# A change to a kernel

A Trainium2 kernel in raw Bass. Each change is traced through the code before it is run; then its result is given, and at the end why.

## The inputs

From the reference program:

~~~python
kernel_name = 'mk_macaron_d4_jaxref_r8_d0d5e8'
~~~

The reference program's inputs, by name, type and shape:

~~~text
L0_attn_src: float32 [16, 256, 128]
L0_attn_Wq: float32 [128, 128]
L0_attn_bq: float32 [128]
L0_attn_Wk: float32 [128, 128]
L0_attn_bk: float32 [128]
L0_attn_Wv: float32 [128, 128]
L0_attn_bv: float32 [128]
L0_attn_Wo: float32 [128, 128]
L0_attn_bo: float32 [128]
L0_ffn_wg: float32 [64, 128]
L0_ffn_shared_w1: float32 [768, 128]
L0_ffn_shared_w2: float32 [128, 384]
L0_ffn_expert_w1: float32 [64, 768, 128]
L0_ffn_expert_w2: float32 [64, 128, 384]
L1_attn_in_W: float32 [128, 128]
L1_attn_in_b: float32 [128]
L1_attn_log_dt: float32 [128]
L1_attn_C: float32 [128, 32, 2]
L1_attn_log_A_real: float32 [128, 32]
L1_attn_A_imag: float32 [128, 32]
L1_attn_D_skip: float32 [128]
L1_attn_glu_W: float32 [256, 128]
L1_attn_glu_b: float32 [256]
L1_attn_out_W: float32 [128, 128]
L1_attn_out_b: float32 [128]
L1_ffn_U1: float32 [128, 32]
L1_ffn_V1: float32 [32, 512]
L1_ffn_b1: float32 [512]
L1_ffn_U2: float32 [512, 32]
L1_ffn_V2: float32 [32, 128]
L1_ffn_b2: float32 [128]
L2_attn_Wq: float32 [128, 128]
L2_attn_Wk: float32 [128, 128]
L2_attn_Wv: float32 [128, 128]
L2_attn_Wo: float32 [128, 128]
L2_attn_global_token_indices: int32 [16]
L2_ffn_W1: float32 [512, 128]
L2_ffn_b1: float32 [512]
L2_ffn_W2: float32 [128, 512]
L2_ffn_b2: float32 [128]
L3_attn_ln_w: float32 [128]
L3_attn_ln_b: float32 [128]
L3_attn_in_proj_w: float32 [512, 128]
L3_attn_conv_w: float32 [256, 1, 4]
L3_attn_conv_b: float32 [256]
L3_attn_x_proj_w: float32 [40, 256]
L3_attn_dt_proj_w: float32 [256, 8]
L3_attn_dt_proj_b: float32 [256]
L3_attn_A_log: float32 [256, 16]
L3_attn_D: float32 [256]
L3_attn_out_proj_w: float32 [128, 256]
L3_ffn_qw: float32 [128, 128]
L3_ffn_qb: float32 [128]
L3_ffn_kw: float32 [128, 32]
L3_ffn_kb: float32 [32]
L3_ffn_vw: float32 [128, 32]
L3_ffn_vb: float32 [32]
L3_ffn_ow: float32 [128, 128]
L3_ffn_ob: float32 [128]
L3_ffn_gate_w: float32 [128, 8]
L3_ffn_w1: float32 [8, 128, 256]
L3_ffn_w2: float32 [8, 256, 128]
L3_ffn_norm1_w: float32 [128]
L3_ffn_norm2_w: float32 [128]
~~~

## The kernel

This version passes the check below. Parts that the changes do not touch are left out, as marked.

~~~python
from contextlib import ExitStack
import concourse.bass as bass
from concourse import mybir
F32 = mybir.dt.float32
BF16 = mybir.dt.bfloat16
U32 = mybir.dt.uint32
I32 = mybir.dt.int32
ALU = mybir.AluOpType
ACT = mybir.ActivationFunctionType
AX_X = mybir.AxisListType.X
P = 128
D = 128
TOKENS = 4096
SEQ = 256
TILES = TOKENS // P
TPG = 4
GROUPS = TILES // TPG
GT = TPG * P
LN_EPS = 1e-5
RMS_EPS = 1e-6
SUB = 80
DUMPS = 4
CHUNK = 20
# ... lines 24 to 29 stand in the diff
        self.nc, self.name, self.ctx, self.sems = nc, name, ExitStack(), []
    def __enter__(self):
        return self
    def __exit__(self, *e):
        self.ctx.__exit__(*e)
        if Phase.left is not self.sems:
            Phase.left = Phase.left + self.sems
    def sb(self, name, shape, dt=F32):
        return self.ctx.enter_context(self.nc.sbuf_tensor(f"{self.name}_{name}", shape, dt))
    def bank(self, name, dt=F32):
        return self.ctx.enter_context(self.nc.psum_tensor(f"{self.name}_{name}", [P, 512], dt))
    def sem(self, name):
        self.sems.append(self.nc.alloc_semaphore(f"{self.name}_{name}"))
        return self.sems[-1]
# ... lines 44 to 48 left out
def ahead(eng, n, unroll, front, body):
    front(0, 0, 0)
    def steps(i, last):
# ... lines 52 to 57 left out
    steps(0, False)
    if n // unroll > 2:
        with eng.Fori(1, n // unroll - 1) as i:
            steps(i, False)
    steps(n // unroll - 1, True)
def stream(eng, n, unroll, step):
    def steps(i, last):
# ... lines 65 to 70 left out
    steps(0, False)
    if n // unroll > 2:
        with eng.Fori(1, n // unroll - 1) as i:
            steps(i, False)
    steps(n // unroll - 1, True)
# ... lines 76 to 81 left out
def tiles4(x, g):
    return x[:, bass.ds(TPG * g, TPG), :]
# ... lines 84 to 88 left out
class Rsqrt:
# ... lines 90 to 94 left out
    def dve(self, v, src, k, scale, eps):
# ... lines 96 to 101 left out
        nc.vector.tensor_scalar(self.y[:, :].bitcast(I32), self.t[:, :].bitcast(I32), -1.0, float(0x5F3759DF),
# ... lines 103 to 131 left out
def weave(eng, n, unroll, group):
    def steps(i, last):
# ... lines 134 to 142 left out
class Front:
    def __init__(self, ph, c, x, rows=None, perm=None, norm=True, scale=None, bias=None, bank=None, at_once=False, late=False):
# ... lines 145 to 185 left out
    def dve_stats(self, v, k):
        nc = self.nc
        n = self.n
        for t in range(n):
            nc.vector.bn_stats(self.st[:, t:t + 1, :], self.x[:, bass.ds(n * k + t, 1), :]).then_inc(self.stats, 1)
# ... lines 191 to 195 left out
    def dve_rows(self, v, k, p, free=None):
# ... lines 197 to 207 left out
        for t in range(TPG):
            if not self.at_once:
                s, rs = slice(t, t + 1), self.rsqrt.y[:, t:t + 1]
            else:
                s = bass.ds(TPG * k + t, 1)
                rs = self.parts[0].y[:, t:t + 1] if first(k) else self.parts[1].y[:, bass.ds(TPG * (k - 1) + t, 1)]
            nc.vector.tensor_scalar(self.xn[p][:, t:t + 1, 0:D], self.x[:, bass.ds(TPG * k + t, 1), :],
                                    self.mv[:, s, 0:1].rearrange("p t o -> p (t o)"), rs, ALU.subtract,
# ... lines 216 to 244 left out
def setup(nc, c, w):
    with Phase(nc, "setup") as ph:
# ... lines 247 to 249 left out
        di = ph.sb("di", [P, CHUNK], I32)
        pi, pf = ph.sb("pi", [P, 1], I32), ph.sb("pf", [P, 1])
        blank_made, block_of = ph.sem("blank_made"), ph.sem("block_of")
# ... lines 253 to 258 left out
        def _(g):
# ... lines 260 to 272 left out
            nc.gpsimd.iota(di[:, :], pattern=[[1, CHUNK]], base=TOKENS, channel_multiplier=0).then_inc(made, 1)
        @block.vector
        def _(v):
            for E in (64, 8):
                nc.vector.memset(c.blank[E][:, :, :], 0.0).then_inc(blank_made, 1)
            nc.vector.memset(c.nil[:, :], 0.0).then_inc(blank_made, 1)
            v.wait_ge(made, 10)
            nc.vector.tensor_scalar(pi[:, :], ti[:, 0:1], 15, None, ALU.bitwise_and).then_inc(block_of, 1)
            v.wait_ge(block_of, 1)
# ... lines 282 to 290 stand in the diff
            nc.vector.tensor_copy(c.ones_b[:, :], c.ones[:, :]).then_inc(out, 1)
def add_output(nc, c, v, ob, o_done, o_free, k):
    v.wait_ge(o_done, k + 1)
    nc.vector.scalar_tensor_tensor(
        out=tiles4(c.x, k), in0=ob[:, :].rearrange("p (t d) -> p t d", t=TPG), scalar=0.5,
        in1=tiles4(c.x, k), op0=ALU.mult, op1=ALU.add).then_inc(o_free, 1)
def lowrank_ffn(nc, c, name, w):
    with Phase(nc, name) as ph:
        R = 32
        def pair(n, shape):
            return [ph.sb(f"{n}{i}", shape) for i in range(2)]
        u1, v1 = ph.sb("u1", [P, R]), ph.sb("v1", [P, P])
        u2, v2 = ph.sb("u2", [P, 4, R]), ph.sb("v2", [P, D])
# ... lines 304 to 323 left out
        def _(g):
            def add_bias(k):
                g.wait_ge(fr.rows_ready, TPG * (k + 1))
                nc.gpsimd.tensor_tensor(tiles4(c.x, k), tiles4(c.x, k), b2[:, :].unsqueeze(1).to_broadcast([P, TPG, D]),
# ... lines 328 to 374 left out
        def _(pe):
            pe.wait_ge(weights, 96)
            def times_u1(k):
# ... lines 378 to 380 left out
                for j in range(4):
                    m = nc.tensor.matmul(pb[R * j:R * j + R, :], u1[:, :], fr.xnT[k % 2][:, :], start=True, stop=True,
                                         tile_position=(0, R * j), skip_group_check=True)
                m.then_inc(p_done, 1)
            def hidden(k):
# ... lines 386 to 388 left out
                for f in range(4):
                    m = nc.tensor.matmul(hb[f][:, :], v1[R * f:R * f + R, :], pT[k % 2][R * f:R * f + R, :], start=True,
                                         stop=True, tile_position=(R * f, 0))
# ... lines 392 to 543 left out
class FullAttention:
    NB, SUBS, LEAD, NX = 16, 8, 14, 7
    DK = 8
    def __init__(self, ph, c, wq, wk, wv, wo, bq=None, bk=None, bv=None, bo=None, addend=None, kept=None):
        def ring(name, n, shape, dt=F32):
            return [ph.sb(f"{name}{i}", shape, dt) for i in range(n)]
        self.nc, self.c, self.ph = ph.nc, c, ph
        self.wq, self.wk, self.wv, self.wo, self.bq, self.bk, self.bv, self.bo = wq, wk, wv, wo, bq, bk, bv, bo
        self.addend, self.kept = addend, kept
# ... lines 553 to 566 left out
        self.on, self.oT = ph.sb("on", [P, T]), ph.sb("oT", [P, T])
# ... lines 568 to 572 left out
        (self.made, self.stats, self.moments, self.shift_ready, self.rows, self.xb_ready, self.turned, self.xnT_ready, self.qk_done,
         self.qkT_ready, self.qk_in, self.v_done, self.v_ready) = (
            ph.sem(s) for s in ("made", "stats", "moments", "shift_ready", "rows", "xb_ready", "turned", "xnT_ready", "qk_done",
# ... lines 576 to 582 left out
    def steps(self):
# ... lines 584 to 606 left out
    def pool_residual(self, g, n):
        if n >= self.NX:
            g.wait_ge(self.finished, n - self.NX + 1)
        g.wait_ge(self.rows, 2 * (n + 1))
# ... lines 611 to 663 left out
    QK_IN, MX_IN = 80, 16
# ... lines 665 to 680 left out
    def dve_rows(self, v, n):
# ... lines 682 to 687 left out
        for t in range(2):
            at = 2 * n + t - 2 * part
            self.nc.vector.tensor_scalar(self.xn[n % 2][:, t, :], self.c.x[:, 2 * n + t, :],
                                         self.mv[:, 2 * n + t, 0:1], self.ln[part].y[:, at:at + 1], ALU.subtract,
                                         ALU.mult).then_inc(self.rows, 1)
# ... lines 693 to 728 left out
    def dve_divide(self, v, n):
        v.wait_ge(self.t_done, n + 1)
        rows = self.pb[:, :].rearrange("p (a c) -> p a c", c=32)
        self.nc.vector.reciprocal(self.rz[:, :, :], rows[:, :, 16:18]).then_inc(self.rz_ready, 1)
# ... lines 733 to 767 left out
    def act_normal(self, a, n):
# ... lines 769 to 772 left out
        for t in range(2):
            at = 2 * n + t - 2 * part
            self.nc.scalar.activation(self.xn[n % 2][:, t, :], self.c.x[:, 2 * n + t, :], ACT.Identity,
                                      bias=self.shift[:, 2 * n + t:2 * n + t + 1],
                                      scale=self.ln[part].y[:, at:at + 1]).then_inc(self.rows, 1)
# ... lines 778 to 848 left out
    def pe_rows(self, pe, n):
        pe.wait_ge(self.rows, 2 * (n + 1))
# ... lines 851 to 899 left out
    def pe_scores(self, pe, sp, q, k):
# ... lines 901 to 906 left out
        rows = slice(32 * i, 32 * i + 32)
# ... lines 908 to 912 left out
    def pe_probs(self, pe, e, q, k):
# ... lines 914 to 922 left out
        rows = slice(32 * i, 32 * i + 32)
# ... lines 924 to 976 left out
class StateKernel:
# ... lines 978 to 990 left out
        self.dr, self.di = ph.sb("dr", [P, N]), ph.sb("di", [P, N])
# ... lines 992 to 1024 left out
    def steps(self, v):
        V, N, M, PI, MAGIC = self.nc.vector, self.N, self.M, self.PI, self.MAGIC
        argr, argi, turns, mag, sn, cs = self.argr, self.argi, self.turns, self.mag, self.sn, self.cs
        nr, ni, tr, ti, den, t0, cr, ci = self.nr, self.ni, self.tr, self.ti, self.den, self.t0, self.cr, self.ci
        ar, ai, dr, di, dt, pr, pi, pt = self.ar, self.ai, self.dr, self.di, self.dt, self.pr, self.pi, self.pt
        big, big2, kk, mf = self.big, self.big2, self.kk, self.mf
        done = [0]
        def link(ins):
            done[0] += 1
            ins.then_inc(self.step, 1)
            v.wait_ge(self.step, done[0])
# ... lines 1036 to 1060 left out
        link(V.scalar_tensor_tensor(out=turns[:, :, :], in0=argi[:, :, :], scalar=-1.0, in1=argi[:, :, :],
                                    op0=ALU.mult, op1=ALU.min))
# ... lines 1063 to 1125 left out
class BlockAttention:
    NB, DK, B = 16, 16, 64
    QK_IN, MX_IN, RING = 80, 16, 5
    def __init__(self, ph, c, wq, wk, wv, wo, bq, bk, bv, bo):
# ... lines 1130 to 1144 left out
        self.on, self.oT = ph.sb("on", [P, T]), ph.sb("oT", [P, T])
# ... lines 1146 to 1148 left out
        (self.made, self.stats, self.moments, self.rows, self.xb_ready, self.turned, self.xnT_ready, self.qk_done,
         self.qkT_ready, self.v_done, self.v_ready) = (
            ph.sem(s) for s in ("made", "stats", "moments", "rows", "xb_ready", "turned", "xnT_ready", "qk_done",
# ... lines 1152 to 1174 left out
    def pool_residual(self, g, n):
        g.wait_ge(self.rows, 2 * (n + 1))
# ... lines 1177 to 1185 left out
    def sp(self, sp):
        for b in range(-4, self.NB):
            n = b + 4
            if self.real(n):
# ... lines 1190 to 1192 left out
                if n >= self.RING:
                    sp.wait_ge(self.e_done, n - self.RING + 1)
# ... lines 1195 to 1198 left out
                sp.dma_start(self.qk[n % self.RING][16:P:32, :, 0, :], self.none[:, :]).then_inc(self.qk_in[n % 2], 16)
# ... lines 1200 to 1214 left out
    def dve_rows(self, v, n):
# ... lines 1216 to 1219 left out
        for t in range(2):
            at = 2 * n + t - 2 * part
            self.nc.vector.tensor_scalar(self.xn[n % 2][:, t, :], self.c.x[:, 2 * n + t, :],
                                         self.mv[:, 2 * n + t, 0:1], self.ln[part].y[:, at:at + 1], ALU.subtract,
                                         ALU.mult).then_inc(self.rows, 1)
# ... lines 1225 to 1232 left out
    def dve_divide(self, v, n):
        v.wait_ge(self.t_done, n + 1)
        rows = self.pb[:, :].rearrange("p (a c) -> p a c", c=32)
        self.nc.vector.reciprocal(self.rz[:, :], rows[:, :, 16]).then_inc(self.rz_ready, 1)
# ... lines 1237 to 1242 left out
    def dve_values(self, v, n):
# ... lines 1244 to 1246 left out
        if n >= self.RING:
            v.wait_ge(self.pv_done, n - self.RING + 1)
# ... lines 1249 to 1334 left out
    def pe_rows(self, pe, n):
        pe.wait_ge(self.rows, 2 * (n + 1))
# ... lines 1337 to 1341 left out
    def pe_strips(self, n, which):
        B = self.B
# ... lines 1344 to 1402 left out
    def pe_weigh(self, pe, n):
        B = self.B
# ... lines 1405 to 1408 left out
        for t in range(2):
            for s in range(2):
                for i in range(4):
                    for k in range(2):
                        rows, at = slice(B * k, B * k + B), (2 * t + s) * B
                        m = self.nc.tensor.matmul(
                            self.acc[k][32 * i:32 * i + 32, at:at + B],
                            self.va[n % self.RING][rows, t, 4 * s + i, :], self.pT[n % 2][rows, i, at:at + B],
# ... lines 1417 to 1446 left out
def block_attention(nc, c, name, w):
    with Phase(nc, name) as ph:
# ... lines 1449 to 1452 left out
        c.kz_of["l1a"] = nc.dram_tensor("l1a_kernel", (D, W_KZ), F32, kind="Internal").ap()
# ... lines 1454 to 1472 left out
        def _(v):
            v.wait_ge(weights, 144)
            nc.vector.tensor_scalar(bqs[:, :], bq[:, :], at.DK ** -0.5, None, ALU.mult).then_inc(ready, 1)
            steps = sk.steps(v)
            def side(b):
                if b != -2:
                    next(steps, None)
# ... lines 1480 to 1495 left out
class WindowMask:
    HALF, NG = 32, 16
    STEPS = 5 + NG + 2 * 7
    def __init__(self, nc, ctx):
        self.nc, self.made = nc, False
        self.addend = ctx.enter_context(nc.sbuf_tensor("addend", [P, 2, SEQ], F32))
        self.kept = ctx.enter_context(nc.sbuf_tensor("kept", [P, 2, SEQ], I32))
    def within(self, ph):
# ... lines 1504 to 1510 stand in the diff
        self.made = True
    def sp(self, sp, w):
        sp.dma_start(self.gi[:, :], w["L2_attn_global_token_indices"][0, :].partition_broadcast(P)).then_inc(self.tokens, 16)
    def pool(self):
        self.nc.gpsimd.iota(self.posi[:, :], pattern=[[P, 2]], base=0, channel_multiplier=1).then_inc(self.placed, 1)
        self.nc.gpsimd.iota(self.cposi, pattern=[[1, SEQ]], base=0, channel_multiplier=0).then_inc(self.placed, 1)
    def dve(self, v):
        nc, gf, gneg, pos, cpos, hit_q, hit_k = self.nc, self.gf, self.gneg, self.pos, self.cpos, self.hit_q, self.hit_k
        done = [0]
        def link(ins):
            done[0] += 1
            ins.then_inc(self.steps, 1)
            v.wait_ge(self.steps, done[0])
# ... lines 1524 to 1541 stand in the diff
            link(nc.vector.tensor_copy(self.kept[:, t, :], d))
            nc.vector.tensor_scalar(d, d, -1.0, 1e30, ALU.add, ALU.mult).then_inc(self.finished, 1)
        v.wait_ge(self.finished, 2)
def window_attention(nc, c, name, w):
    with Phase(nc, name) as ph:
# ... lines 1547 to 1551 left out
        at = FullAttention(ph, c, wq, wk, wv, wo, addend=mask.addend, kept=mask.kept)
# ... lines 1553 to 1562 left out
        def _(g):
# ... lines 1564 to 1566 left out
            at.pool(g, lambda b: g.wait_ge(mask.steps, mask.STEPS) if b == -1 and fresh else None)
# ... lines 1568 to 1575 left out
            at.act(a)
        @block.tensor
        def _(pe):
            pe.wait_ge(weights, 64)
# ... lines 1580 to 1589 stand in the diff
    TABLES_CLEARED = 16 * 2 * TABLES
def clear(c, sp, name):
    if name not in c.to_clear:
        return
    c.to_clear.remove(name)
    m = c.mixtures[name]
    blocks = m.rows.rearrange("(n p i) r -> n p i r", p=P, i=CHUNK)
    for n in range(SLOTS // (P * CHUNK)):
        sp.dma_start(blocks[n], c.blank[m.E][:, :, :]).then_inc(m.rows_cleared, 16)
    for t in m.tables:
        sp.dma_start(t[0:TOKENS, :].rearrange("(p n i) d -> p n (i d)", p=P, i=8),
                     c.nil[:, :].unsqueeze(1).to_broadcast([P, TILES // 8, 8 * D])).then_inc(m.tables_cleared, 16)
        sp.dma_start(t[TOKENS:, :].rearrange("(p i) d -> p (i d)", i=4),
                     c.nil[0:SUB, 0:4 * D]).then_inc(m.tables_cleared, 16)
# ... lines 1604 to 1644 left out
        xt = tiles4(self.c.x, k)
        self.nc.vector.scalar_tensor_tensor(out=xt, in0=self.ob[:, :].rearrange("p (t d) -> p t d", t=TPG), scalar=0.5,
                                            in1=xt, op0=ALU.mult, op1=ALU.add).then_inc(self.o_free, 1)
def n_par(k, f):
# ... lines 1649 to 1655 stand in the diff
        rows = m.rows
        idx = [ph.sb(f"idx{i}", [P, TPG, K], U32) for i in range(DEPTH)]
        first_slot = ph.sb("first_slot", [P, E])
        lg, gates, slot, over = (ph.sb(s, [P, TPG, E]) for s in ("lg", "gates", "slot", "over"))
        top, topi, topf = ph.sb("top", [P, TPG, 8]), ph.sb("topi", [P, TPG, 8], U32), ph.sb("topf", [P, TPG * K])
        slotf, mx, total = ph.sb("slotf", [P, TPG * K]), ph.sb("mx", [P, TPG]), ph.sb("total", [P, TPG])
        hot, pick = ph.sb("hot", [P, TPG * K, E]), ph.sb("pick", [P, TPG * K, E])
        mask, cum = ph.sb("mask", [P, TPG, E], BF16), [ph.sb(f"cum{i}", [P, E], BF16) for i in range(2)]
        part = ph.sb("part", [P, E], BF16)
# ... lines 1665 to 1667 left out
        fr = Front(ph, c, source, norm=(kind == "softmax"), at_once=True, late=True)
        lb, rb = ph.bank("logits"), ph.bank("rank")
        (weights, consts, row_ready, l_done, l_ready, e_ready, steps, masked, ranked, cum_ready, sent_ready) = (
            ph.sem(s) for s in ("weights", "consts", "row_ready", "l_done", "l_ready", "e_ready", "steps", "masked",
                                "ranked", "cum_ready", "sent_ready"))
        full, leastf, least_ready = [ph.sb(f"full{i}", [P, 1], I32) for i in range(DEPTH)], ph.sb("leastf", [P, 1]), ph.sem(
            "least_ready")
# ... lines 1675 to 1680 stand in the diff
        def _(sp):
            for dst, src in loads:
                sp.dma_start(dst[:], w[src]).then_inc(weights, 16)
            clear(c, sp, name[:-1])
# ... lines 1685 to 1689 left out
        def _(g):
            g.sem_inc(rows_free, DEPTH)
            last_slot = g.to_reg(SLOTS - 1)
            fr.pool_start(g)
            def scatters(u, sent):
                for t in range(TPG):
                    for j in range(K):
                        g.indirect_dma_start(out=rows, out_offset=bass.IndirectOffsetOnAxis(
                            ap=idx[u][:, t, j:j + 1], axis=0), in_=row[u][:, t, :], in_offset=None,
                            bounds_check=last_slot, oob_is_err=False).then_inc(sent, 16)
            def body(i, u, k):
# ... lines 1701 to 1709 left out
                least = g.value_load(full[u][0:1, 0:1], min_val=0, max_val=TOKENS)
# ... lines 1711 to 1719 left out
        def _(v):
            nc.vector.tensor_scalar(first_slot[:, :], c.expert_id[:, 0:E], float(CAP), None, ALU.mult).then_inc(consts, 1)
# ... lines 1722 to 1725 left out
            STEPS = 19 if kind == "softmax" else 16
# ... lines 1727 to 1730 left out
            def group(at, nxt):
# ... lines 1732 to 1735 left out
                def link(*ins, wait=True):
                    for x in ins:
                        x.then_inc(steps, 1)
                    done[0] += 1 if len(ins) == 1 else 0
                    if wait:
                        v.wait_ge(steps, STEPS * k + done[0])
                v.wait_ge(l_done, k + 1)
                l3 = lb[:, 0:TPG * E].rearrange("p (t e) -> p t e", t=TPG)
                def spread(a):
                    return a.unsqueeze(2).to_broadcast([P, TPG, E])
                if kind == "softmax":
                    link(nc.vector.tensor_reduce(mx[:, :], l3, AX_X, ALU.max))
                    nc.vector.tensor_tensor(lg[:, :, :], l3, spread(mx[:, :]), ALU.subtract).then_inc(l_ready, 1)
# ... lines 1749 to 1755 left out
                hold(v, c.mark_v, steps, STEPS * k + done[0])
# ... lines 1757 to 1759 left out
                hold(v, c.mark_v, steps, STEPS * k + done[0])
# ... lines 1761 to 1764 left out
                link(nc.vector.tensor_tensor(hot[:, :, :],
                                             c.expert_id[:, 0:E].unsqueeze(1).to_broadcast([P, TPG * K, E]),
                                             topf[:, :].unsqueeze(2).to_broadcast([P, TPG * K, E]), ALU.is_equal))
                with nc.allow_low_precision("zeros and ones"):
                    nc.vector.tensor_reduce(mask[:, :, :], hot[:, :, :].rearrange("p (t j) e -> p t e j", t=TPG), AX_X,
# ... lines 1770 to 1780 left out
                if kind == "softmax":
                    link(nc.vector.tensor_scalar(total[:, :], total[:, :], 2.0 ** -23, None, ALU.max))
                else:
                    link(nc.vector.tensor_scalar(total[:, :], total[:, :], 1e-6, None, ALU.add))
                link(nc.vector.reciprocal(total[:, :], total[:, :]))
# ... lines 1786 to 1793 stand in the diff
                link(nc.vector.tensor_scalar(over[:, :, :], r3, float(CAP), FAR, ALU.is_ge, ALU.mult), wait=False)
                link(nc.vector.tensor_tensor(slot[:, :, :], r3,
                                             first_slot[:, :].unsqueeze(1).to_broadcast([P, TPG, E]), ALU.add))
                link(nc.vector.tensor_tensor(slot[:, :, :], slot[:, :, :], over[:, :, :], ALU.add))
                link(nc.vector.tensor_tensor(pick[:, :, :].rearrange("p (t j) e -> p t j e", t=TPG),
                                             hot[:, :, :].rearrange("p (t j) e -> p t j e", t=TPG),
                                             slot[:, :, :].unsqueeze(2).to_broadcast([P, TPG, K, E]), ALU.mult))
                link(nc.vector.tensor_reduce(slotf[:, :], pick[:, :, :], AX_X, ALU.add))
                assert done[0] == STEPS, done
                if may_fill:
                    nc.vector.tensor_reduce(leastf[:, :], rb[:, 0:E], AX_X, ALU.min).then_inc(least_ready, 1)
                    v.wait_ge(least_ready, k + 1)
                    nc.vector.tensor_copy(full[u][:, :], leastf[:, :]).then_inc(sent_ready, 1)
                nc.vector.tensor_copy(idx[u][:, :, :].rearrange("p t j -> p (t j)"), slotf[:, :]).then_inc(sent_ready, 1)
# ... lines 1808 to 1817 left out
        def _(a):
            def group(at, nxt):
# ... lines 1820 to 1822 left out
                if kind == "softmax":
                    a.wait_ge(l_ready, k + 1)
                    nc.scalar.activation(lg[:, :, :], lg[:, :, :], ACT.Exp).then_inc(e_ready, 1)
                else:
                    a.wait_ge(l_done, k + 1)
                    nc.scalar.activation(lg[:, :, :], lb[:, 0:TPG * E].rearrange("p (t e) -> p t e", t=TPG),
                                         ACT.Sigmoid).then_inc(e_ready, 1)
                a.wait_ge(rows_free, k + 1)
                nc.scalar.activation(row[u][:, :, 0:D], fr.xn[u % 2][:, :, :], ACT.Copy).then_inc(row_ready, 1)
# ... lines 1832 to 1840 left out
        def _(pe):
            pe.wait_ge(weights, 16 * len(loads))
            pe.wait_ge(consts, 2)
            def group(at, nxt):
# ... lines 1845 to 1850 left out
                for t in range(TPG):
                    m = nc.tensor.matmul(lb[:, t * E:(t + 1) * E], fr.xnT[u % 2][:, t * P:(t + 1) * P], wg[:, :],
# ... lines 1853 to 1861 left out
                for t in range(TPG):
                    o = rb[:, t * E:(t + 1) * E]
# ... lines 1864 to 1880 left out
class Matrices:
# ... lines 1882 to 1886 left out
    def load(self, sp, e, place):
        sp.dma_start(self.t1[place][:, :], self.w1[bass.ds(e, 1), :, :].rearrange("a p f -> (a p) f")
                     ).then_inc(self.loaded[place], 16)
        sp.dma_start(self.t2[place][:, :, :], self.w2[bass.ds(e, 1), :, :, :].rearrange("a p c d -> (a p) c d")
                     ).then_inc(self.loaded[place], 16)
    def load_first(self, sp):
        for e in range(self.places):
# ... lines 1894 to 1902 stand in the diff
        stay = mats.places == E
        RING = 5 if U % 4 else 4
        assert U % RING == 0 and (unroll if stay else PER == 1 and mats.places == U)
        row = [ph.sb(f"row{i}", [sub, A, R]) for i in range(U)]
        xeT = [ph.sb(f"xeT{i}", [P, S]) for i in range(2)]
        sT = [ph.sb(f"sT{i}", [P, KC * S]) for i in range(2)]
        gT = [ph.sb(f"gT{i}", [P, KC * S]) for i in range(2)]
        y = [ph.sb(f"y{i}", [sub, A, D]) for i in range(RING)]
        idx = [ph.sb(f"idx{i}", [sub, A], U32) for i in range(RING)]
        xb = ph.bank("x")
# ... lines 1913 to 1919 stand in the diff
        V = unroll or U
        def use(i, u):
            return (V * i + u) // U + 1 if isinstance(i, int) else i + 1
        def expert(i, u):
            return (V * i + u) // PER if isinstance(i, int) else V * i + u
        @block.sync
        def _(sp):
            def load(i, u):
                n, p = U * i + u, u % U
                if not isinstance(n, int) or n >= U:
                    sp.wait_ge(y_ready, n - U + 1)
                    if not stay:
                        mats.load(sp, n, p)
                sp.dma_start(row[p][:, :, :], rows[bass.ds(S * n, S), :].rearrange("(a p) r -> p a r", p=sub)
                             ).then_inc(loaded[p], 16)
            for u in range(U):
                load(0, u)
            with sp.Fori(1, units // U) as i:
                for u in range(U):
                    load(i, u)
        @block.tensor
        def _(pe):
            def matrix(tiles, i, u):
                return tiles[expert(i, u) if stay else u % U]
# ... lines 1944 to 1946 left out
            def turn(i, u, n):
                pe.wait_ge(loaded[u % U], 16 * use(i, u))
                if not first(n):
                    pe.wait_ge(xe_ready, n)
                for a in range(A):
                    mm = nc.tensor.transpose(xb[:, a * sub:(a + 1) * sub], row[u % U][:, a, 0:D], c.ident[0:sub, 0:sub])
                mm.then_inc(turned, 1)
            def hidden(i, u, n):
                p = u % 2
                pe.wait_ge(xe_ready, n + 1)
                if not stay:
                    pe.wait_ge(mats.loaded[u % U], mats.LOADED * use(i, u))
# ... lines 1959 to 1962 left out
            def output(i, u, n):
# ... lines 1964 to 1967 left out
                for a in range(A):
# ... lines 1969 to 1982 left out
            stream(pe, units, V, step)
        @block.scalar
        def _(a_):
# ... lines 1986 to 2003 left out
            stream(a_, units, V, step)
        @block.vector
        def _(v):
            def step(at):
                i, u, n = at(0)
                p = u % 2
                if gated:
# ... lines 2011 to 2019 stand in the diff
                                        ALU.mult).then_inc(y_ready, 1)
# ... lines 2021 to 2033 stand in the diff
                    g.indirect_dma_start(out=tables[p], out_offset=bass.IndirectOffsetOnAxis(
# ... lines 2035 to 2042 stand in the diff
        acc = [ph.sb(f"acc{i}", [P, TABLES, GT]) for i in range(DEPTH)]
        s01, out = [ph.sb(f"s01{i}", [P, GT]) for i in range(2)], ph.sb("out", [P, GT])
        loaded = [ph.sem(f"loaded{i}") for i in range(DEPTH)]
        steps, free, weights, squared, scaled, applied = (
            ph.sem(s) for s in ("steps", "free", "weights", "squared", "scaled", "applied"))
# ... lines 2048 to 2054 left out
        def _(sp):
            if source is not None:
                sp.dma_start(nw[:, :], w[norm][0, :].partition_broadcast(P)).then_inc(weights, 16)
            def load(i, u):
# ... lines 2059 to 2061 left out
                for t in range(TABLES):
                    sp.dma_start(acc[u][:, t, :].rearrange("p (t d) -> p t d", t=TPG),
                                 tables[t][bass.ds(GT * k, GT), :].rearrange("(t p) d -> p t d", p=P)
# ... lines 2065 to 2071 left out
        def _(a):
            def body(i, u, k):
                a.wait_ge(steps, k + 1)
# ... lines 2075 to 2085 left out
        def _(v):
            if source is not None:
                v.wait_ge(weights, 16)
            def sums(i, u, k):
                if not isinstance(k, int) or k >= 2:
                    v.wait_ge(applied if source is None else scaled, k - 1)
                v.wait_ge(loaded[u], 16 * TABLES * (i + 1))
                nc.vector.tensor_tensor(s01[u % 2][:, :], acc[u][:, 0, :], acc[u][:, 1, :], ALU.add).then_inc(free, 1)
                v.wait_ge(free, k + 1)
                if source is not None:
                    s3 = s01[u % 2][:, :].rearrange("p (t d) -> p t d", t=TPG)
                    nc.vector.tensor_tensor(s3, s3, tiles4(source, k), ALU.add).then_inc(steps, 1)
# ... lines 2098 to 2129 left out
def moe64(nc, c, name, w):
# ... lines 2131 to 2135 left out
    combine(nc, c, name + "c", m.tables)
# ... lines 2137 to 2217 left out
class Convolution:
    CH, RING = 8, 12
# ... lines 2220 to 2226 left out
    def load(self, sp, s):
        src = self.kz[self.CH * s:self.CH * s + self.CH, 0:1]
        src = bass.AP(tensor=src.tensor, offset=src.offset, ap=[[1, P], [W_KZ, self.CH], [1, SEQ]])
        sp.dma_start(self.top[s % self.RING][:, :, :], src).then_inc(self.loaded[s], 16)
# ... lines 2231 to 2239 left out
    c.kz_of[name] = nc.dram_tensor(f"{name}_kernel", (D, W_KZ), F32, kind="Internal").ap()
# ... lines 2241 to 2258 left out
def s4d_input(nc, c, name, w, cv):
    with Phase(nc, name) as ph:
# ... lines 2261 to 2263 left out
        weights, u_done, u_ready, x_ready, blank = (
            ph.sem(s) for s in ("weights", "u_done", "u_ready", "x_ready", "blank"))
# ... lines 2266 to 2274 left out
        def _(g):
            fr.pool_start(g)
            nc.gpsimd.memset(cv.u[:, :, 0:16], 0.0).then_inc(blank, 1)
            g.wait_ge(weights, 48)
            for k in range(GROUPS):
                g.wait_ge(fr.rows_ready, TPG * (k + 1))
                xt = tiles4(c.x, k)
                nc.gpsimd.tensor_tensor(xt, xt, bo[:, :].unsqueeze(1).to_broadcast([P, TPG, D]), ALU.add
                                        ).then_inc(blank, 1)
        @block.vector
        def _(v):
            def residual(k):
                v.wait_ge(blank, k + 2)
                xt = tiles4(c.x, k)
                nc.vector.tensor_tensor(xt, xt, fr.xn[k % 2][:, :, :], ALU.add).then_inc(x_ready, 1)
            def inputs(k):
                v.wait_ge(u_done, k + 1)
                nc.vector.tensor_tensor(
                    cv.u[:, :, 16:48].rearrange("p d (q m) -> p m q d", q=2)[:, 2 * k:2 * k + 2, :, :],
                    ub[k % 2][:, :].rearrange("p (m q d) -> p m q d", m=2, q=2),
                    bin_[:, :].unsqueeze(1).unsqueeze(1).to_broadcast([P, 2, 2, D]), ALU.add).then_inc(u_ready, 1)
# ... lines 2296 to 2326 left out
def s4d_mix(nc, c, name, w, cv):
    with Phase(nc, name) as ph:
        wg, wo, bg = ph.sb("wg", [P, 2 * D]), ph.sb("wo", [P, D]), ph.sb("bg", [P, 2])
        yb = [ph.bank(f"y{i}") for i in range(2)]
        DEPTH = 4
# ... lines 2332 to 2439 left out
def mamba(nc, c, name, w):
    with Phase(nc, name + "m") as ph:
# ... lines 2442 to 2446 left out
        def rows_of(n, shape=None, dt=F32):
# ... lines 2448 to 2465 left out
        b_rows = [nc.dram_tensor(f"{name}_b{i}", (N, GT), F32, kind="Internal").ap() for i in range(2)]
# ... lines 2467 to 2504 left out
        def _(g):
            G = nc.gpsimd
            def split_rows(k, q):
                if q == 0:
# ... lines 2509 to 2511 left out
                    G.tensor_tensor(rest[:, :], dbc[:, :], parts[k % 2][:, :], ALU.subtract).then_inc(rest_ready, 1)
                else:
                    g.wait_ge(split, 2 * k + 2)
                    G.tensor_tensor(rest[:, :], rest[:, :], parts[k % 2][:, :], ALU.subtract).then_inc(rest_ready, 1)
# ... lines 2516 to 2519 left out
            def steps_by_inputs(k):
# ... lines 2521 to 2524 left out
                for j in range(CC):
                    hold(g, c.mark_g, du_ready, CC * k + j + 1)
                    G.memset(dl[j][k % 2][:, SEQ:SEQ + 1], EDGE).then_inc(edge, 1)
# ... lines 2528 to 2569 left out
        def _(a):
            A = nc.scalar
            def rows(k):
# ... lines 2573 to 2591 left out
            def read_xz(k, j):
# ... lines 2593 to 2599 left out
                A.activation(dst, src, ACT.Copy).then_inc(xz_read, 1)
            def read_conv(k):
# ... lines 2602 to 2604 left out
                A.activation(xs[0][k % 2][:, :], mb[:, :], ACT.Identity, bias=cb[:, 0:1]).then_inc(conv_read, 1)
            def silus(k):
                a.wait_ge(xz_read, 4 * k + 4)
                for j in range(CC):
                    A.activation(zs[j][k % 2][:, :], zs[j][k % 2][:, :], ACT.Silu).then_inc(silu_z, 1)
                a.wait_ge(conv_read, k + 1)
                A.activation(xs[0][k % 2][:, :], xs[0][k % 2][:, :], ACT.Silu).then_inc(xs_ready, 1)
                a.wait_ge(conv_done, CC * k + 2)
                A.activation(xs[1][k % 2][:, :], mb[:, :], ACT.Silu, bias=cb[:, 1:2]).then_inc(xs_ready, 1)
            def read_dbc(k):
# ... lines 2615 to 2617 left out
                A.activation(dbc[:, :], mb[:, :], ACT.Copy).then_inc(dbc_ready, 1)
# ... lines 2619 to 2622 left out
            def read_dt(k, j):
                a.wait_ge(dt_done, CC * k + j + 1)
                A.activation(ra[j][:, :], mb[:, :], ACT.Relu, bias=dtb[:, j:j + 1])
                A.activation(ve[j][:, :], mb[:, :], ACT.Abs, bias=dtb[:, j:j + 1]).then_inc(dt_read, 1)
            def softplus(k):
                for j in range(CC):
                    a.wait_ge(dt_read, CC * k + j + 1)
                    A.activation(ve[j][:, :], ve[j][:, :], ACT.Exp, scale=-1.0).then_inc(exped, 1)
                for j in range(CC):
                    a.wait_ge(exped, CC * k + j + 1)
                    A.activation(ve[j][:, :], ve[j][:, :], ACT.Ln, bias=1.0).then_inc(soft, 1)
# ... lines 2634 to 2647 left out
            A.activation(al[:, :, :], al[:, :, :], ACT.Exp).then_inc(rates, 1)
# ... lines 2649 to 2662 left out
            A.activation(sel[:, :, :], self_[:, :, :], ACT.Copy).then_inc(selected, 1)
# ... lines 2664 to 2882 left out
def program(nc, w, out, which=range(12)):
    Phase.left = []
    with ExitStack() as ctx:
        c = Consts()
        def sb(name, shape, dt=F32):
            return ctx.enter_context(nc.sbuf_tensor(name, shape, dt))
        c.x = sb("x_state", [P, TILES, D])
        c.ident, c.mirror, c.ones, c.below = (
            sb(n, [P, P]) for n in ("ident", "mirror", "ones", "below"))
        c.mark_v, c.mark_g, c.mark_a, c.mark_p = (
            ctx.enter_context(nc.semaphore(f"mark_{n}")) for n in ("vector", "gpsimd", "scalar", "tensor"))
# ... lines 2894 to 2900 stand in the diff
            if s in which:
                c.mixtures[name] = Mixture(nc, ctx, name, E)
                c.to_clear.append(name)
        c.mask = WindowMask(nc, ctx) if 7 in which else None
# ... lines 2905 to 2911 left out
def layouts(a):
# ... lines 2913 to 2917 left out
    def row(v):
        return v.reshape(1, -1)
    def chunks(m):
        return m.reshape(-1, P, m.shape[-1]).transpose(1, 0, 2)
    def same(m):
        return m
    def four(m):
        m = m.reshape(m.shape[:-1] + (4, 1, 8))
        return np.broadcast_to(m, m.shape[:-2] + (4, 8)).reshape(m.shape[:-3] + (P,))
    def spread(m):
        return m.reshape(m.shape[:-1] + (4, 4, 8)).swapaxes(-1, -3).swapaxes(-2, -3).reshape(m.shape)
    def halves(m):
        m = m.reshape(m.shape[:-1] + (2, 4, 16))
        return m.swapaxes(-3, -2).swapaxes(-2, -1).reshape(m.shape[:-3] + (P,))
    def gathered(m):
        return m.reshape(2, 2, 4, 8, -1).transpose(0, 2, 1, 3, 4).reshape(m.shape)
    plan = {
        "L0_attn_Wq": halves, "L0_attn_Wk": halves, "L0_attn_Wv": same, "L0_attn_Wo": same,
        "L0_attn_bq": lambda v: cols(halves(v)), "L0_attn_bk": lambda v: cols(halves(v)), "L0_attn_bv": row, "L0_attn_bo": row,
# ... lines 2937 to 2939 left out
        "L1_attn_in_W": t, "L1_attn_in_b": row, "L1_attn_log_dt": cols, "L1_attn_C": lambda m: m.transpose(0, 2, 1),
        "L1_attn_log_A_real": same, "L1_attn_A_imag": same, "L1_attn_D_skip": cols,
        "L1_attn_glu_W": t, "L1_attn_glu_b": cols, "L1_attn_out_W": t, "L1_attn_out_b": row,
        "L1_ffn_U1": same, "L1_ffn_V1": lambda m: m.reshape(32, 4, P).swapaxes(0, 1).reshape(P, P), "L1_ffn_b1": cols, "L1_ffn_U2": chunks, "L1_ffn_V2": lambda m: np.concatenate([m] * 4),
        "L1_ffn_b2": row,
        "L2_attn_Wq": lambda m: spread(m.T), "L2_attn_Wk": lambda m: spread(m.T), "L2_attn_Wv": t,
        "L2_attn_Wo": lambda m: gathered(m.T), "L2_attn_global_token_indices": row,
        "L2_ffn_W1": t, "L2_ffn_b1": cols, "L2_ffn_W2": lambda m: chunks(m.T), "L2_ffn_b2": row,
# ... lines 2948 to 2953 left out
        "L3_ffn_vb": lambda v: row(four(v)), "L3_ffn_ow": gathered, "L3_ffn_ob": row, "L3_ffn_gate_w": same, "L3_ffn_w1": same,
        "L3_ffn_w2": lambda m: m.reshape(8, 2, P, D).transpose(0, 2, 1, 3),
        "L3_ffn_norm1_w": row, "L3_ffn_norm2_w": row,
    }
    out = {n: np.ascontiguousarray(f(np.asarray(a[n]))) for n, f in plan.items()}
    out["x"] = np.ascontiguousarray(np.asarray(a["L0_attn_src"]).reshape(TOKENS, D))
    return out
def kernel(**inputs):
# ... lines 2962 to 2966 left out
    for name, a in layouts(inputs).items():
        arrays[f"in_{name}"] = a
        w[name] = nc.dram_tensor(f"in_{name}", a.shape, mybir.dt.from_np(a.dtype), kind="ExternalInput").ap()
    out = nc.dram_tensor("out", (TOKENS, D), F32, kind="ExternalOutput").ap()
# ... lines 2971 to 2973 left out
~~~

## The check

Each version is built for the chip and then run in the instruction-level simulator with its race detector on. The run must end, and the outputs must be finite and agree with the reference within bounds. A version can fail by a data race, a semaphore race, a deadlock, NaN or inf, wrong values, a read of memory that it has not written, or a refusal by the build. The simulator fills memory that was never written with NaN and refuses most reads of bytes that still belong to an earlier tile. The race detector takes semaphore waits and drains, with what follows from them, as order. Queue order serves between TensorE's matmuls and transposes, except in the row-tile case below; on another engine it does not order a compute instruction's write after an earlier compute instruction's read, whatever the distance. It also counts as data races, when nothing orders them, two engines on one PSUM bank and 32-partition quadrant, reads included; two matmuls from different row tiles of one tiling mode into one bank and quadrant; and two Pool instructions in which different Q7 cores both read or both write the same 16 partitions, the cores being counted from each operand's start partition. A wait on an engine's compute instruction covers its earlier compute instructions. Most reads of SBUF or PSUM bytes last written under another tensor's name are refused, padding included.

## Change 1, to the kernel above

~~~diff
--- before.py
+++ after.py
@@ -24,6 +24,7 @@
 SLOTS = 10240
 TABLES = 2
 FAR = 65536.0
+TABLE = TOKENS + DUMPS * SUB
 class Phase:
     left = []
     def __init__(self, nc, name):
@@ -282,9 +283,9 @@
             nc.vector.tensor_scalar(pf[:, :], pi[:, :], float(CHUNK), None, ALU.mult).then_inc(block_of, 1)
             v.wait_ge(block_of, 2)
             v.wait_ge(blank_made, 3)
-            for E in (64, 8):
-                nc.vector.tensor_scalar(c.blank[E][:, :, D + E:], di[:, :].unsqueeze(2), pf[:, 0:1], None, ALU.add
-                                        ).then_inc(blank_made, 1)
+            nc.vector.tensor_scalar(c.blank[64][:, :, D + 64:], di[:, :].unsqueeze(2), pf[:, 0:1], None, ALU.add
+                                    ).then_inc(blank_made, 1)
+            nc.vector.memset(c.blank[8][:, :, D + 8:], FAR).then_inc(blank_made, 1)
             nc.vector.tensor_copy(c.token_id[:, :], ti[:, :]).then_inc(out, 1)
             nc.vector.tensor_copy(c.expert_id[:, :], ei[:, :]).then_inc(out, 1)
             nc.vector.tensor_copy(c.below_b[:, :], c.below[:, :]).then_inc(out, 1)
@@ -1504,7 +1505,7 @@
         NG = self.NG
         self.gi, self.gf, self.gneg = ph.sb("gi", [P, NG], I32), ph.sb("gf", [P, NG]), ph.sb("gneg", [P, NG])
         self.posi, self.pos = ph.sb("posi", [P, 2], I32), ph.sb("pos", [P, 2])
-        self.cpos, self.hit_q = ph.sb("cpos", [P, SEQ]), ph.sb("hit_q", [P, 2])
+        self.cpos, self.hit_q = self.addend[:, 1, :], ph.sb("hit_q", [P, 2])
         self.cposi, self.hit_k = self.kept[:, 0, :], self.kept[:, 1, :].bitcast(F32)
         self.tokens, self.placed, self.steps, self.finished = (
             ph.sem(x) for x in ("tokens", "placed", "mask_steps", "mask_finished"))
@@ -1524,18 +1525,18 @@
         v.wait_ge(self.tokens, 16)
         v.wait_ge(self.placed, 2)
         link(nc.vector.tensor_copy(pos[:, :], self.posi[:, :]))
-        link(nc.vector.tensor_copy(cpos[:, :], self.cposi))
+        link(nc.vector.tensor_copy(cpos, self.cposi))
         link(nc.vector.tensor_copy(gf[:, :], self.gi[:, :]))
         link(nc.vector.tensor_scalar(gneg[:, :], gf[:, :], 0.0, float(SEQ), ALU.is_lt, ALU.mult))
         link(nc.vector.tensor_tensor(gf[:, :], gf[:, :], gneg[:, :], ALU.add))
-        link(nc.vector.tensor_scalar(hit_k, cpos[:, :], gf[:, 0:1], None, ALU.is_equal))
+        link(nc.vector.tensor_scalar(hit_k, cpos, gf[:, 0:1], None, ALU.is_equal))
         for n in range(1, self.NG):
-            link(nc.vector.scalar_tensor_tensor(hit_k, cpos[:, :], gf[:, n:n + 1], hit_k, ALU.is_equal, ALU.max))
+            link(nc.vector.scalar_tensor_tensor(hit_k, cpos, gf[:, n:n + 1], hit_k, ALU.is_equal, ALU.max))
         for t in range(2):
             link(nc.vector.tensor_scalar(gneg[:, :], gf[:, :], pos[:, t:t + 1], None, ALU.is_equal))
             link(nc.vector.tensor_reduce(hit_q[:, t:t + 1], gneg[:, :], AX_X, ALU.max))
             d = self.addend[:, t, :]
-            link(nc.vector.tensor_scalar(d, cpos[:, :], pos[:, t:t + 1], None, ALU.subtract))
+            link(nc.vector.tensor_scalar(d, cpos, pos[:, t:t + 1], None, ALU.subtract))
             link(nc.vector.scalar_tensor_tensor(d, d, -1.0, d, ALU.mult, ALU.max))
             link(nc.vector.tensor_scalar(d, d, float(self.HALF), hit_q[:, t:t + 1], ALU.is_le, ALU.max))
             link(nc.vector.tensor_tensor(d, d, hit_k, ALU.max))
@@ -1580,10 +1581,15 @@
             at.pe(pe)
 class Mixture:
     def __init__(self, nc, ctx, name, E):
-        self.E, self.R = E, D + E + 1
+        self.apart = E == 8
+        self.E, self.R = E, D + (2 * E if self.apart else E + 1)
         self.rows = nc.dram_tensor(f"{name}_rows", (SLOTS, self.R), F32, kind="Internal").ap()
-        self.tables = [nc.dram_tensor(f"{name}_table{i}", (TOKENS + DUMPS * SUB, D), F32, kind="Internal").ap()
-                       for i in range(TABLES)]
+        if self.apart:
+            self.all_tables = nc.dram_tensor(f"{name}_tables", (TABLES * TABLE, D), F32, kind="Internal").ap()
+            self.tables = [self.all_tables[i * TABLE:(i + 1) * TABLE, :] for i in range(TABLES)]
+        else:
+            self.tables = [nc.dram_tensor(f"{name}_table{i}", (TABLE, D), F32, kind="Internal").ap()
+                           for i in range(TABLES)]
         self.rows_cleared, self.tables_cleared = (
             ctx.enter_context(nc.semaphore(f"{name}_{n}_cleared")) for n in ("rows", "tables"))
     ROWS_CLEARED = 16 * (SLOTS // (P * CHUNK))
@@ -1649,7 +1655,7 @@
     return f % 2
 def route(nc, c, name, w, source, m, gate, E, K, CAP, kind, mats, shared=None):
     with Phase(nc, name) as ph:
-        R = D + E + 1
+        R = m.R
         wg = ph.sb("wg", [P, E])
         DEPTH = 4
         row = [ph.sb(f"row{i}", [P, TPG, R]) for i in range(DEPTH)]
@@ -1675,6 +1681,7 @@
         sent, rows_free = [ph.sem(f"sent{i}") for i in range(2)], ph.sem("rows_free")
         PER = 16 * TPG * K
         may_fill = TOKENS * K > SLOTS
+        apart = m.apart
         block = ph.block(drained=False)
         loads = [(wg, gate)] + ([(sw1, "L0_ffn_shared_w1"), (sw2, "L0_ffn_shared_w2")] if shared else [])
         @block.sync
@@ -1786,8 +1793,13 @@
                 v.wait_ge(rows_free, k + 1)
                 link(nc.vector.tensor_tensor(row[u][:, :, D:D + E], gates[:, :, :], spread(total[:, :]), ALU.mult),
                      wait=False)
-                nc.vector.tensor_copy(row[u][:, :, R - 1:R], c.token_id[:, bass.ds(TPG * k, TPG)].unsqueeze(2)
-                                      ).then_inc(steps, 1)
+                token = c.token_id[:, bass.ds(TPG * k, TPG)].unsqueeze(2)
+                if apart:
+                    second = hot[:, :, :].rearrange("p (t j) e -> p t j e", t=TPG)[:, :, 1, :]
+                    nc.vector.scalar_tensor_tensor(row[u][:, :, D + E:R], second, float(TABLE),
+                                                   token.to_broadcast([P, TPG, E]), ALU.mult, ALU.add).then_inc(steps, 1)
+                else:
+                    nc.vector.tensor_copy(row[u][:, :, R - 1:R], token).then_inc(steps, 1)
                 done[0] += 1
                 v.wait_ge(ranked, k + 1)
                 r3 = rb[:, 0:TPG * E].rearrange("p (t e) -> p t e", t=TPG)
@@ -1894,9 +1906,9 @@
             self.load(sp, e, e)
     LOADED = 32
 def experts(nc, c, name, w, m, mats, E, C1, KC, A, gated, sub=SUB, U=4, unroll=None):
-    rows, tables = m.rows, m.tables
+    rows, tables, apart = m.rows, m.tables, m.apart
     with Phase(nc, name) as ph:
-        R = D + E + 1
+        R = m.R
         S = A * sub
         units = SLOTS // S
         PER = units // E
@@ -1913,7 +1925,7 @@
         hb = [[ph.bank(f"h{i}{j}") for j in range(2)] for i in range(2)]
         ob = [ph.bank(f"o{i}") for i in range(2)]
         loaded = [ph.sem(f"loaded{i}") for i in range(U)]
-        added = [ph.sem(f"added{i}") for i in range(2)]
+        added = [ph.sem(f"added{i}") for i in range(RING if apart else 2)]
         turned, xe_ready, h_done, s_ready, g_ready, o_done, y_ready, idx_ready = (
             ph.sem(s) for s in ("turned", "xe_ready", "h_done", "s_ready", "g_ready", "o_done", "y_ready", "idx_ready"))
         block = ph.block(drained=False)
@@ -2011,9 +2023,13 @@
                     v.wait_ge(s_ready, n + 1)
                     nc.vector.tensor_tensor(gT[p][:, :], hb[p][0][:, 0:KC * S], sT[p][:, :], ALU.mult).then_inc(g_ready, 1)
                 if not isinstance(n, int) or n >= RING:
-                    v.wait_ge(added[(u - RING) % 2], 16 * A * ((V // 2) * i + (u - RING) // 2 + 1))
+                    if apart:
+                        v.wait_ge(added[u % RING], 16 * A * (n // RING))
+                    else:
+                        v.wait_ge(added[(u - RING) % 2], 16 * A * ((V // 2) * i + (u - RING) // 2 + 1))
                 v.wait_ge(loaded[u % U], 16 * use(i, u))
-                nc.vector.tensor_copy(idx[u % RING][:, :], row[u % U][:, :, R - 1]).then_inc(idx_ready, 1)
+                where = D + E + expert(i, u) if apart else R - 1
+                nc.vector.tensor_copy(idx[u % RING][:, :], row[u % U][:, :, where]).then_inc(idx_ready, 1)
                 v.wait_ge(o_done, n + 1)
                 nc.vector.tensor_tensor(y[u % RING][:, :, :], ob[p][0:sub, 0:A * D].rearrange("p (a d) -> p a d", a=A),
                                         row[u % U][:, :, bass.ds(D + expert(i, u), 1)].to_broadcast([sub, A, D]),
@@ -2021,13 +2037,19 @@
             stream(v, units, V, step)
         @block.gpsimd
         def _(g):
-            last_row = g.to_reg(TOKENS + DUMPS * SUB - 1)
+            last_row = g.to_reg((TABLES if apart else 1) * TABLE - 1)
             g.wait_ge(m.tables_cleared, m.TABLES_CLEARED)
             def step(at):
                 i, u, n = at(0)
                 p = u % 2
                 hold(g, c.mark_g, idx_ready, n + 1)
                 hold(g, c.mark_g, y_ready, n + 1)
+                if apart:
+                    for a in range(A):
+                        g.indirect_dma_start(out=m.all_tables, out_offset=bass.IndirectOffsetOnAxis(
+                            ap=idx[u % RING][:, a:a + 1], axis=0), in_=y[u % RING][:, a, :], in_offset=None,
+                            bounds_check=last_row, oob_is_err=False).then_inc(added[u % RING], 16)
+                    return
                 if not isinstance(n, int) or n >= 2:
                     hold(g, c.mark_g, added[p], 16 * A * ((V // 2) * i + u // 2))
                 for a in range(A):
@@ -2035,8 +2057,8 @@
                         ap=idx[u % RING][:, a:a + 1], axis=0), in_=y[u % RING][:, a, :], in_offset=None,
                         bounds_check=last_row, oob_is_err=True, compute_op=ALU.add).then_inc(added[p], 16)
             stream(g, units, V, step)
-            for p in range(2):
-                g.wait_ge(added[p], 16 * (units * A // 2))
+            for t in added:
+                g.wait_ge(t, 16 * (units * A // len(added)))
 def combine(nc, c, name, tables, source=None, norm=None, w=None):
     with Phase(nc, name) as ph:
         DEPTH = 4
@@ -2894,7 +2916,7 @@
         c.ident_b = sb("ident_b", [P, P], BF16)
         c.below_b, c.ones_b = sb("below_b", [P, P], BF16), sb("ones_b", [P, P], BF16)
         c.token_id, c.expert_id = sb("token_id", [P, TILES]), sb("expert_id", [P, 64])
-        c.blank = {E: sb(f"blank{E}", [P, CHUNK, D + E + 1]) for E in (64, 8)}
+        c.blank = {E: sb(f"blank{E}", [P, CHUNK, D + n]) for E, n in ((64, 65), (8, 16))}
         c.nil = sb("nil", [P, 8 * D])
         c.mixtures, c.to_clear, c.kz_of = {}, [], {}
         for s, name, E in ((0, "l0f1", 64), (2, "l0f2", 64), (9, "l3f1", 8), (11, "l3f2", 8)):
~~~

### Trace

**Step 1. Hunks in order.**
- Top: `TABLE = TOKENS + DUMPS * SUB` = 4416.
- setup: `c.blank[8][:, :, D + 8:]` is memset to `FAR`; `blank[64]` is kept. `blank_made` still rises twice.
- WindowMask: `cpos` becomes `self.addend[:, 1, :]`, no longer its own tensor.
- Mixture: for E == 8, `R` goes from 137 to 144, and both tables become halves of one DRAM tensor `all_tables` of 8832 rows.
- route: `R = m.R`; for E == 8 the index part is eight columns, written by one `scalar_tensor_tensor` that reads `hot` and `c.token_id`.
- experts: for E == 8 there are `RING` semaphores `added`, a new DVE wait, a per-expert index column, a plain scatter into `all_tables`, no Pool wait on `added`, and a new bound and end wait.
- program: `blank8` is [P, 20, 144].

**Step 2. Is blank8's index region written safely?** Both blanks are memset to 0.0 first, with `blank_made` at 3 after `nil`, and `v.wait_ge(blank_made, 3)` precedes the new memset. The overlapping write is therefore ordered. The slice is columns 136 to 143, all of the index part. The later increments are again two, so any consumer's total is unchanged.

**Step 3. Does `cpos` survive long enough in `addend[:, 1, :]`?** The copy from `cposi` writes it, and `link` waits on it. The `hit_k` loop only reads it. At t = 0, `d = addend[:, 0, :]`, so every write to `d` lands in the other half; `tensor_copy(self.kept[:, 0, :], d)` overwrites `cposi`, already consumed. At t = 1, `tensor_scalar(d, cpos, pos...)` has out equal to in, an exact overlay and not a shifted one, so the half-split of the two-port mode does no harm. No later line reads `cpos`. `hit_k` in `kept[:, 1, :]` is last read by the max before the copy into that half. Links number 5 + 16 + 14 = 35, equal to `STEPS`. The t = 0 final `tensor_scalar` is not linked but touches only half 0.

**Step 4. Do shapes agree for R = 144?** `blocks[n]` has [P, 20, 144], and so does `blank8`. `row` in route is [P, 4, 144]: 0:128 from the ScalarE Copy, 128:136 the gates, 136:144 the new write. All bytes scattered are written. In experts, `row` is [sub, A, 144], matching the `rows` rearrange. For E = 64, `R` stays 193 and `blank64` stays D + 65.

**Step 5. Is the new route instruction legal and ordered?** The argument order out, in0, scalar, in1 is that of the WindowMask calls. `second` is `hot[p, t, 1, e]`, shape [P, 4, 8]; `token.to_broadcast([P, TPG, E])` starts from [P, 4, 1]; the output is [P, 4, 8]. It needs K of at least 2 and means exactly two tables only for K = 2; the call is left out, but CAP = 10240/8 = 1280 with 4096·2/8 = 1024 picks per expert fits K = 2.

`hot` was linked after its write, so the read is ordered. Could the next group's write of `hot` race with this read? The instruction increments `steps`, `done[0] += 1` counts it, and the link on `slot` waits for a total that includes it and `over`. Even within the group that wait closes the question. `row[u]` is guarded by `v.wait_ge(rows_free, k + 1)`. The values, at most 4416 + 4095 = 8511, are exact in fp32.

**Step 6. Do two slots name one table row?** For expert e the column holds 4416·[e is second] + token. A token's first pick goes to row token, its second to 4416 + token, so no two filled slots share a row. Plain writes replace adds, onto zeroed tables. A pick beyond CAP leaves zero, as before. Blank slots hold 65536, above `last_row` = 8831, with `oob_is_err=False`; they are dropped, as overflow indices in route are.

**Step 7. Is the column the right expert's?** `where = D + E + expert(i, u)`. For a register `i`, `expert` returns `V * i + u`, which is right only if PER is 1. One unit holds at most 4·128 = 512 slots, since `ob` gives `A * D` at most 512 columns, so with E = 8 PER exceeds 1. The assert then forces `stay` with `unroll`, and the passing code's gate column already needs an integer `i`. So n is an integer and `n // RING` is plain arithmetic.

**Step 8. Ring reuse.** Suppose A = 2, RING = 5, 40 units (the call is left out). Units 0 to 4 do not wait. Unit 5 waits `added[0]` ≥ 16·2·1 = 32, which is unit 0's two scatters. Unit 22 waits `added[2]` ≥ 32·4 = 128: units 2, 7, 12, 17. Unit 39 waits `added[4]` ≥ 32·7. Can a later DMA fill such a count? Unit n's own scatter needs `y_ready`, after this wait, so the total is exact and each wait means all data landed. Both `idx` and `y` are written after it. The ends are 16·(80 // 5) = 256 per semaphore, exactly 8 units each. With RING = 4 the same identity holds when 4 divides the units. `u % RING` equals `n % RING` provided V is a multiple of RING; V is left out, though `row[u % U]` already needs a multiple of U.

**Step 9. What did the removed Pool wait order?** It kept accumulates into one table from overlapping, a read-modify-write hazard that the Trainium skill's DMA page describes. With distinct rows and no accumulate there is no shared destination byte. Does the detector take a whole tensor as the target? Route issues TPG·K scatters into `rows` without a wait between them, and the old step issued A into one table; that form is accepted. Clearing is ordered by `g.wait_ge(m.tables_cleared, ...)`, with the count of 64 unchanged.

**Step 10. Table views.** `t[TOKENS:, :]` of a slice has 320 rows = 80·4. Combine reads `tables[t][bass.ds(GT * k, GT), :]` under the same tensor name. The scatter uses the unsliced tensor, so offset 0. The Pool's end waits cover every semaphore before the phase ends; the phase hand-over itself is left out.

**Step 11. Space and semaphores.** `blank8` grows 560 bytes per partition, while the phase that calls `mask.within` loses 1024. Route's rows grow 448. The totals cannot be formed from the printed lines. Two or three more semaphores are needed in an experts phase.

**Step 12. Weighing.** The riskiest access is the unordered plain scatter into `all_tables`; the `second * TABLE + token` column closes it by making rows distinct. Remaining doubt lies in the unseen K, V and space totals. The forecast is that the version will pass.

Verdict before the run: it passes the check (chance of passing: 84 in 100).

### Result

The version passed the check. It also gave the right result on a Trainium2 chip.

## Why change 1 passed

A near version failed with a data race:

~~~text
RaceCondition: Single-core race (core 0)
WRITE(l3f1_tables) without proper synchronization with prior op WRITE(l3f1_tables) that updates l3f1e_added2 to 16, but this WRITE only waited on l3f1e_added2 >= 0 since its last clear or decrement (546 increments before that are not counted). Both are SDMA packets (numbered per (queue, engine) ring, over the whole run, in the order their producers registered them): prior is packet #612 on SWDGE queue 0 (qPoolDynamic) engine 8; current is packet #615 on SWDGE queue 0 (qPoolDynamic) engine 0: different SDMA engines of one queue, and nothing but a waited semaphore orders packets across engines.  [cut]
[cut]
~~~

From that version to this one:

~~~diff
--- before.py
+++ after.py
@@ -284,8 +284,7 @@
             v.wait_ge(block_of, 2)
             v.wait_ge(blank_made, 3)
-            for E in (64, 8):
-                n = c.blank[E].shape[2] - D - E
-                nc.vector.tensor_scalar(c.blank[E][:, :, D + E:], di[:, :].unsqueeze(2).to_broadcast([P, CHUNK, n]),
-                                        pf[:, 0:1], None, ALU.add).then_inc(blank_made, 1)
+            nc.vector.tensor_scalar(c.blank[64][:, :, D + 64:], di[:, :].unsqueeze(2), pf[:, 0:1], None, ALU.add
+                                    ).then_inc(blank_made, 1)
+            nc.vector.memset(c.blank[8][:, :, D + 8:], FAR).then_inc(blank_made, 1)
             nc.vector.tensor_copy(c.token_id[:, :], ti[:, :]).then_inc(out, 1)
             nc.vector.tensor_copy(c.expert_id[:, :], ei[:, :]).then_inc(out, 1)
@@ -2050,5 +2049,5 @@
                         g.indirect_dma_start(out=m.all_tables, out_offset=bass.IndirectOffsetOnAxis(
                             ap=idx[u % RING][:, a:a + 1], axis=0), in_=y[u % RING][:, a, :], in_offset=None,
-                            bounds_check=last_row, oob_is_err=True).then_inc(added[u % RING], 16)
+                            bounds_check=last_row, oob_is_err=False).then_inc(added[u % RING], 16)
                     return
                 if not isinstance(n, int) or n >= 2:
~~~

The easiest place to break is `indirect_dma_start(out=m.all_tables, ...)`. The old `hold(g, c.mark_g, added[p], ...)`, which ordered each table's adds, is skipped by the `return`. The DVE's wait on `added[u % RING]` orders only units `RING` apart, so no two plain writes in flight together may share a row.

Filled slots are safe: `second * TABLE + token` sends a token's two picks to rows token and 4416 + token.

Unfilled slots are the trap. 10240 slots hold at most 8192 picks, so at least 2048 stay blank. In the near version they held `di` plus `pf`, which is 4096 plus the slot number modulo 320: blank slots 320 apart named one dump row, within the bound 8831. Its message reports two SDMA writes to `l3f1_tables` on engines 8 and 0, the current one having waited only on `l3f1e_added2 >= 0`. The rows are not named, but filled slots write the same rows in both versions and the passing one has no race, so the shared row was a dump row.

`memset(c.blank[8][:, :, D + 8:], FAR)` puts 65536 there, and `bounds_check=last_row, oob_is_err=False` drops those writes. In the earlier kernel the same dump rows were protected by that `hold`.

The rule is in the message and on the Trainium skill's DMA page: one queue does not order writes across engines, a waited semaphore does. The near version on a chip: not run. `combine` reads only token rows, so harm there looks unlikely.

The trace in hindsight. The forecast was right. Step 6 decided it: distinct rows for filled slots, and blanks at 65536, above 8831, dropped. Step 9 then asked what the removed wait had ordered and closed it with those distinct rows. Step 12 credits only the `second * TABLE + token` column, while the near failure turned on the blanks that step 6 had covered. The counts of 35 links, 8511, 256 per semaphore, 560, 1024 and 448 bytes recount correctly.

Step 5's K and CAP, and step 8's A = 2, RING = 5 and 40 units, rested on a call left out. The result settles the open doubts on space and legality for the build, and shows the values right with the actual parameters.

To carry over. When serialized accumulating scatters become unordered plain scatters, check that every row index is unique across all in-flight units, padding slots included, or falls outside the bound with `oob_is_err=False`.
